# A change to a kernel

A Trainium2 kernel in Tile. Each change is traced through the code before it is run; then its result is given, and at the end why.

## The inputs

From the reference program:

~~~python
kernel_name = 'mk_adaln_ffn_d1_seqx_r2_d1fd78'
~~~

The reference program's inputs, by name, type and shape:

~~~text
x: float32 [8, 512, 1024]
cond_2048: float32 [8, 1024]
L0_cond_Wq: float32 [512, 512]
L0_cond_Wk: float32 [512, 512]
L0_cond_Wv: float32 [512, 512]
L0_cond_b: float32 [1]
L0_ffn_weight: int8 [1024, 1024]
L0_ffn_w_scale: float32 [1024, 1]
L0_ffn_bias: float32 [1024]
~~~

## The kernel

This version passes the check below.

~~~python
import math
from contextlib import ExitStack
import concourse.bass as bass
import concourse.tile as tile
from concourse import mybir
from concourse.masks import make_identity
from concourse._compat import with_exitstack
F32 = mybir.dt.float32
F16 = mybir.dt.float16
BF = mybir.dt.bfloat16
I8 = mybir.dt.int8
I32 = mybir.dt.int32
F32R = mybir.dt.float32r
AF = mybir.ActivationFunctionType
ALU = mybir.AluOpType
AX = mybir.AxisListType
PSUM = bass.MemoryType.PSUM
P = 128
DH = 32
HG = P // DH
HALF = 512
NEG = 1e30
HIGH = 3.0e38
ROUND = 12582912.0
EPS = 1e-7
@with_exitstack
def kernel_body(
    ctx: ExitStack,
    tc: tile.TileContext,
    x: bass.AP,
    cond: bass.AP,
    condT: bass.AP,
    wqT: bass.AP,
    wkT: bass.AP,
    wvT: bass.AP,
    att_b: bass.AP,
    w8T: bass.AP,
    w_scale: bass.AP,
    bias: bass.AP,
    out: bass.AP,
):
    nc = tc.nc
    B, C, T = x.shape
    N = out.shape[2]
    NG = C // P
    NT = T // P
    NH = T // HALF
    HN = HALF // P
    n_groups = B * NG
    n_halves = n_groups * NH
    n_steps = n_halves * NT
    SG = NH * NT
    UH = HG * HN
    SCALE = 1.0 / math.sqrt(DH)
    const = ctx.enter_context(tc.tile_pool(name="const", bufs=1))
    xpool = ctx.enter_context(tc.tile_pool(name="x", bufs=5))
    mpool = ctx.enter_context(tc.tile_pool(name="mask", bufs=2))
    qkpool = ctx.enter_context(tc.tile_pool(name="qk", bufs=2))
    stack = ctx.enter_context(tc.tile_pool(name="stack", bufs=4))
    epool = ctx.enter_context(tc.tile_pool(name="e", bufs=3))
    small = ctx.enter_context(tc.tile_pool(name="small", bufs=2))
    work = ctx.enter_context(tc.tile_pool(name="work", bufs=1))
    ps_s = ctx.enter_context(tc.tile_pool(name="ps_s", bufs=2, space=PSUM))
    ps_m = ctx.enter_context(tc.tile_pool(name="ps_m", bufs=1, space=PSUM))
    ps_av = ctx.enter_context(tc.tile_pool(name="ps_av", bufs=1, space=PSUM))
    ps_job = ctx.enter_context(tc.tile_pool(name="ps_job", bufs=1, space=PSUM))
    def bank(name, dtype=F32, shape=(P, HALF)):
        return ps_job.tile(list(shape), dtype, tag="job", name=name)
    x_sb = {}
    def load_x(b, c):
        x_sb[b, c] = xpool.tile([P, T], F32, tag="x", name=f"x_{b}_{c}")
        nc.sync.dma_start(x_sb[b, c], x[b, c * P : (c + 1) * P, :])
    w_qk = {}
    def load_w(i, which):
        cols = slice(i % NG * P, (i % NG + 1) * P)
        name, src = (("wq", wqT), ("wk", wkT))[which]
        w = const.tile([P, NG, P], F32, tag=name, name=f"{name}_{i}")
        nc.sync.dma_start(w, src[:, cols].rearrange("(c p) o -> p c o", p=P))
        w_qk[i, which] = w
    wv_sb = const.tile([P, NG, C], F32, tag="wv", name="wv")
    load_w(0, 0)
    load_x(0, 0)
    load_x(0, 1)
    nb = const.tile([P, 1], F32, tag="nb", name="nb")
    nc.sync.dma_start(nb, att_b[0].partition_broadcast(P))
    cT = const.tile([P, B, NT], F32, tag="cT", name="cT")
    nc.sync.dma_start(cT, condT)
    nc.vector.tensor_scalar(nb, nb, NEG, None, ALU.add)
    ident = const.tile([P, P], BF, tag="ident", name="ident")
    make_identity(nc, ident)
    ones_b = const.tile([P, P], BF, tag="ones_b", name="ones_b")
    nc.gpsimd.memset(ones_b, 1.0)
    ones_f = const.tile([P, DH], F32, tag="ones_f", name="ones_f")
    nc.gpsimd.memset(ones_f, 1.0)
    rounding = const.tile([P, 2], F32, tag="rounding", name="rounding")
    nc.gpsimd.memset(rounding[:, 0:1], ROUND)
    nc.gpsimd.memset(rounding[:, 1:2], -ROUND)
    parts = []
    for a in range(2):
        part = const.tile([P, HN, HG, DH], BF, tag=f"part{a}", name=f"part{a}")
        nc.gpsimd.memset(part, 0.0)
        parts.append(part)
    w8_sb = const.tile([P, NT, N], BF, tag="w8", name="w8_sb")
    ws_sb = const.tile([P, N], F32, tag="ws", name="ws_sb")
    bias_sb = const.tile([P, N], F32, tag="bias", name="bias_sb")
    def load_ffn():
        nc.sync.dma_start(ws_sb, w_scale[0].partition_broadcast(P))
        nc.sync.dma_start(bias_sb, bias[0].partition_broadcast(P))
        for k in range(NT):
            w8 = work.tile([P, N // 4], I32, tag=("o", "o16")[k % 2], name=f"w8raw_{k}")
            nc.sync.dma_start(w8, w8T[k * P : (k + 1) * P, :])
            nc.gpsimd.tensor_copy(w8_sb[:, k, :], w8.bitcast(I8))
    masks = {}
    def load_mask(b):
        raw = work.tile([P, T], F32, tag="xr", name=f"mask_{b}")
        nc.sync.dma_start(raw, cond[b].partition_broadcast(P))
        masks[b] = raw
    def prepare_mask(b):
        raw = masks[b]
        top = mpool.tile([P, 1], F32, tag="top", name=f"top_{b}")
        nc.vector.tensor_reduce(top, raw, AX.X, ALU.max)
        row = mpool.tile([P, T], BF, tag="row", name=f"row_{b}")
        nc.vector.tensor_scalar(row, raw, top, nb, ALU.subtract, ALU.mult)
        kbias = mpool.tile([P, NT], F32, tag="kbias", name=f"kbias_{b}")
        nc.vector.tensor_scalar(kbias, cT[:, b, :], top, nb, ALU.subtract, ALU.mult)
        masks[b] = row, top, kbias
    full = {}
    splits = {}
    def project(i, which, h, part):
        b, g = divmod(i, NG)
        name = "qk"[which]
        w = w_qk[i, which]
        cols = slice(h * HALF, (h + 1) * HALF)
        if part == 0:
            jobs[name] = bank(f"{name}ps_{i}_{h}")
        acc = jobs[name]
        for c in range(part * NG // 2, (part + 1) * NG // 2):
            nc.tensor.matmul(acc, w[:, c, :], x_sb[b, c][:, cols], start=(c == 0), stop=(c == NG - 1))
        if part == 0:
            return
        if h == 0:
            high = work.tile([P, T], F32R, tag=f"{name}h", name=f"{name}h_{i}")
            low = work.tile([P, T], F32R, tag=f"{name}l", name=f"{name}l_{i}")
            splits[i, which] = high, low
        high, low = splits[i, which]
        f = qkpool.tile([P, HALF], F32, tag=f"{name}{h}", name=f"{name}f_{i}_{h}")
        full[i, which, h] = f
        top = masks[b][1]
        for dst in (high[:, cols], f):
            if which == 0:
                nc.scalar.activation(dst, acc, AF.Copy, scale=top)
            else:
                nc.scalar.copy(dst, acc)
        def rest():
            if which == 0:
                nc.vector.scalar_tensor_tensor(
                    low[:, cols], acc, top, high[:, cols].bitcast(F32), ALU.mult, ALU.subtract
                )
            else:
                nc.vector.tensor_tensor(
                    low[:, cols], acc, high[:, cols].bitcast(F32), ALU.subtract
                )
        later.append(rest)
    v_sb = {}
    def project_v(i, h, part):
        b, g = divmod(i, NG)
        HK = NT // 2
        if part == 0:
            jobs["v"] = bank(f"vps_{i}_{h}", shape=(P, HK, P))
        if h == 0 and part == 0:
            v_sb[i] = work.tile([P, NT, P], F32, tag="v", name=f"v_{i}", bufs=2)
        acc = jobs["v"]
        for t in range(part * HK // 2, (part + 1) * HK // 2):
            k = h * HK + t
            for c in range(NG):
                nc.tensor.matmul(
                    acc[:, t, :],
                    x_sb[b, c][:, k * P : (k + 1) * P],
                    wv_sb[:, c, g * P : (g + 1) * P],
                    start=(c == 0),
                    stop=(c == NG - 1),
                )
        if part == 1:
            nc.scalar.copy(v_sb[i][:, h * HK : (h + 1) * HK, :], acc)
    stacks = {}
    def stack_head(i, j, which):
        order = ((0, 0, 1, 1), (0, 1, 0, 1))[which]
        high_low = splits[i, which]
        s = stack.tile([P, T], F32R, tag="qk"[which], name=f"{'qk'[which]}s_{i}_{j}")
        for a, part in enumerate(order):
            nc.sync.dma_start(
                s[a * DH : (a + 1) * DH, :].bitcast(F32),
                high_low[part][j * DH : (j + 1) * DH, :].bitcast(F32),
            )
        stacks[i, j, which] = s
    tops = {}
    def maxima(k):
        X, u = divmod(k, UH)
        i, h = divmod(X, NH)
        j, n = divmod(u, HN)
        q, kk = stacks[i, j, 0], stacks[i, j, 1]
        row = masks[i // NG][0]
        if u == 0:
            tops[X] = small.tile([P, HN, HG], F32, tag="tops", name=f"tops_{X}")
        acc = ps_m.tile([P, NH, HALF], F32, tag="m", name=f"mps_{k}")
        n0 = h * HN + n
        for a in range(NH):
            nc.tensor.matmul(
                acc[:, a, :],
                q[:, n0 * P : (n0 + 1) * P],
                kk[:, a * HALF : (a + 1) * HALF],
                start=True,
                stop=True,
            )
        rest = work.tile([P, T], BF, tag="rest", name=f"rest_{k}")
        nc.vector.tensor_tensor_reduce(
            out=rest,
            in0=acc.rearrange("p h t -> p (h t)"),
            in1=row,
            scale=-1.0,
            scalar=HIGH,
            op0=ALU.add,
            op1=ALU.min,
            accum_out=tops[X][:, n, j : j + 1],
        )
    shifts = {}
    def split_tops(X):
        left = tops.pop(X)
        part = parts[X % 2]
        for s in range(3):
            piece = part[:, :, :, s]
            nc.gpsimd.tensor_copy(piece, left)
            if s < 2:
                nc.gpsimd.tensor_tensor(left, left, piece, ALU.subtract)
    def place_tops(X):
        tr = bank(f"trps_{X}", BF, (P, HN, P))
        for n in range(HN):
            nc.tensor.transpose(tr[:, n, :], parts[X % 2][:, n].rearrange("p j r -> p (j r)"), ident)
        shifts[X] = small.tile([P, HN, P], BF, tag="shift", name=f"shift_{X}")
        nc.vector.tensor_copy(shifts[X], tr)
    exps = {}
    sums = {}
    def scores(s):
        X, kc = divmod(s, NT)
        i, h = divmod(X, NH)
        kbias = masks[i // NG][2]
        q = full[i, 0, h]
        kh, k0 = divmod(kc, HN)
        k = full[i, 1, kh]
        shift = shifts[X].rearrange("p n t -> p (n t)")
        accs = [ps_s.tile([P, 2, HALF], F32, tag="s", name=f"sps_{s}_{a}") for a in range(2)]
        for j in range(HG):
            r = slice(j * DH, (j + 1) * DH)
            nc.tensor.matmul(
                accs[j // 2][:, j % 2, :], ones_b[r, :], shift[r, :], start=True, stop=False
            )
        for j in range(HG):
            r = slice(j * DH, (j + 1) * DH)
            nc.tensor.matmul(
                accs[j // 2][:, j % 2, :],
                k[r, k0 * P : (k0 + 1) * P],
                q[r, :],
                start=False,
                stop=True,
            )
        e = epool.tile([P, HG, HALF], F32, tag="e", name=f"e_{s}")
        for a, acc in enumerate(accs):
            nc.scalar.activation(
                e[:, 2 * a : 2 * a + 2, :], acc, AF.Exp, bias=kbias[:, kc : kc + 1], scale=SCALE
            )
        exps[s] = e
    def add_up(s):
        X, kc = divmod(s, NT)
        if kc == 0:
            return
        if kc == 1:
            sums[X] = work.tile([P, HG, HALF], F32, tag="sum", name=f"sum_{X}", bufs=2)
        other = exps[s - 1] if kc == 1 else sums[X]
        pieces = HG if s % SG in (9, 15) else 1
        for a in range(pieces):
            js = slice(a * HG // pieces, (a + 1) * HG // pieces)
            nc.gpsimd.tensor_tensor(sums[X][:, js, :], other[:, js, :], exps[s][:, js, :], ALU.add)
    accs_av = {}
    ys = {}
    def product(s):
        X, kc = divmod(s, NT)
        i, h = divmod(X, NH)
        if kc == 0:
            accs_av[X] = ps_av.tile([P, HALF], F32, tag="av", name=f"av_{X}")
        for j in range(HG):
            r = slice(j * DH, (j + 1) * DH)
            nc.tensor.matmul(
                accs_av[X][r, :],
                v_sb[i][:, kc, r],
                exps[s][:, j, :],
                start=(kc == 0),
                stop=(kc == NT - 1),
            )
        if kc == NT - 1:
            if h == 0:
                ys[i] = work.tile([P, T], F32, tag="y", name=f"y_{i}", bufs=2)
            nc.scalar.copy(ys[i][:, h * HALF : (h + 1) * HALF], accs_av.pop(X))
    dens = {}
    def denominators(X):
        acc = bank(f"dps_{X}")
        for j in range(HG):
            nc.tensor.matmul(
                acc[j * DH : (j + 1) * DH, :], ones_f, sums[X][:, j, :], start=True, stop=True
            )
        del sums[X]
        dens[X] = work.tile([P, HALF], F32, tag="den", name=f"den_{X}")
        nc.vector.tensor_copy(dens[X], acc)
    def normalise(X, step):
        i, h = divmod(X, NH)
        d = dens[X]
        if step < HN:
            piece = d[:, step * P : (step + 1) * P]
            nc.vector.reciprocal(piece, piece)
        else:
            y = ys[i][:, h * HALF : (h + 1) * HALF]
            nc.vector.tensor_tensor(y, y, d, ALU.mult)
    quants = {}
    def quantise(i, step):
        y = ys[i]
        if step == 0:
            scale = small.tile([P, 1], F32, tag="scale", name=f"scale_{i}")
            nc.vector.tensor_reduce(scale, y, AX.X, ALU.max, apply_absolute_value=True)
            nc.vector.tensor_scalar(scale, scale, EPS, 1.0 / 127.0, ALU.max, ALU.mult)
            inv = small.tile([P, 1], F32, tag="inv", name=f"inv_{i}")
            nc.vector.reciprocal(inv, scale)
            quants[i] = inv, scale
        elif step == 1:
            nc.scalar.activation(y, y, AF.Identity, bias=rounding[:, 0:1], scale=quants[i][0])
        else:
            qt = work.tile([P, T], BF, tag="qt", name=f"qt_{i}")
            nc.scalar.activation(qt, y, AF.Identity, bias=rounding[:, 1:2])
            del ys[i]
            quants[i] = qt, quants[i][1]
    outs = {}
    def turn(i):
        qt, scale = quants.pop(i)
        tr = bank(f"qtps_{i}", BF, (P, NT, P))
        for k in range(NT):
            nc.tensor.transpose(tr[:, k, :], qt[:, k * P : (k + 1) * P], ident)
        qT = work.tile([P, NT, P], BF, tag="qT", name=f"qT_{i}")
        nc.vector.tensor_scalar(qT, tr, -128.0, 127.0, ALU.max, ALU.min)
        outs[i] = qT, scale
    def linear(i, h):
        b, g = divmod(i, NG)
        if h == 0:
            xr = work.tile([P, T], F32, tag="xr", name=f"xr_{i}")
            nc.sync.dma_start(xr, x[b, g * P : (g + 1) * P, :])
            o = work.tile([P, N], F32, tag="o", name=f"o_{i}")
            o16 = work.tile([P, N], F16, tag="o16", name=f"o16_{i}")
            outs[i] += xr, o, o16
        qT, scale, xr, o, o16 = outs[i]
        cols = slice(h * HALF, (h + 1) * HALF)
        acc = bank(f"fps_{i}_{h}")
        for k in range(NT):
            nc.tensor.matmul(acc, qT[:, k, :], w8_sb[:, k, cols], start=(k == 0), stop=(k == NT - 1))
        def rest():
            nc.vector.scalar_tensor_tensor(
                o[:, cols], acc, scale, ws_sb[:, cols], ALU.mult, ALU.mult
            )
        def finish():
            nc.gpsimd.tensor_tensor(o16[:, cols], o[:, cols], bias_sb[:, cols], ALU.add)
            nc.gpsimd.tensor_tensor(o[:, cols], o16[:, cols], xr[:, cols], ALU.add)
            if h == NH - 1:
                nc.sync.dma_start(out[b, g * P : (g + 1) * P, :], o)
                del outs[i]
        later.append(rest)
        next_step.append(finish)
    ctx.enter_context(
        tc.manual_schedule(
            engines={
                mybir.EngineType.PE,
                mybir.EngineType.DVE,
                mybir.EngineType.Activation,
                mybir.EngineType.Pool,
            }
        )
    )
    jobs = {}
    later = []
    next_step = []
    def flush(items):
        while items:
            items.pop(0)()
    LEAD = 1
    Q0 = 13 - 2 * SG
    def group(i):
        return 0 <= i < n_groups
    def half(X):
        return 0 <= X < n_halves
    def before_units(i, slot):
        if slot == 6 and group(i - 1):
            denominators(2 * i - 1)
        if slot == 12 and group(i):
            denominators(2 * i)
        if slot in (7, 15):
            X = 2 * i + (1 if slot == 7 else 2)
            if half(X):
                place_tops(X)
    def between_units(i, slot):
        if slot in (13, 14) and group(i + 2):
            project(i + 2, 0, 0, slot - 13)
        if slot in (0, 1) and group(i + 1):
            project(i + 1, 0, 1, slot)
        if 2 <= slot < 6 and group(i + 1):
            h, part = divmod(slot - 2, 2)
            project(i + 1, 1, h, part)
        if 8 <= slot < 12 and group(i + 1):
            h, part = divmod(slot - 8, 2)
            project_v(i + 1, h, part)
        if slot == 15 and group(i - 1):
            turn(i - 1)
        if slot in (6, 12) and group(i - 2):
            linear(i - 2, slot // 12)
    def after_units(i, slot):
        if 6 <= slot <= 10 and group(i - 1):
            normalise(2 * i - 1, slot - 6)
        if slot >= 12 and group(i):
            normalise(2 * i, slot - 12)
        if slot == 0 and group(i - 1):
            normalise(2 * i - 2, 4)
        if 11 <= slot <= 13 and group(i - 1):
            quantise(i - 1, slot - 11)
        if group(i + 1):
            b, g = divmod(i + 1, NG)
            if slot in (1, 2, 4, 6):
                stack_head(i + 1, (slot + 1) // 2 if slot > 1 else 0, 0)
            if slot in (5, 6):
                stack_head(i + 1, slot - 5, 1)
                if slot == 6:
                    stack_head(i + 1, 2, 1)
                    stack_head(i + 1, 3, 1)
            if slot in (2, 6) and group(i + 2):
                load_w(i + 2, slot // 6)
            if g == NG - 2 and slot == 13 and b + 1 < B:
                load_mask(b + 1)
            if g == NG - 1 and b + 1 < B:
                if slot == 1:
                    prepare_mask(b + 1)
                if slot == 7:
                    load_x(b + 1, 0)
                if slot == 11:
                    for c in range(1, NG):
                        load_x(b + 1, c)
    load_mask(0)
    load_x(0, 2)
    load_x(0, 3)
    load_w(0, 1)
    prepare_mask(0)
    for s in range(Q0, n_steps):
        i, slot = divmod(s, SG)
        if s >= 0:
            scores(s)
        if s >= 1:
            product(s - 1)
        late = s % NT == NT - 1
        if late and half((s + 1) // NT):
            split_tops((s + 1) // NT)
        flush(next_step)
        if late and s >= 1:
            add_up(s - 1)
        if s >= 0 and s % NT != NT - 2:
            add_up(s)
        before_units(i, slot)
        k = 2 * (s + NT + LEAD)
        if 0 <= k < n_halves * UH:
            maxima(k)
        between_units(i, slot)
        if 0 <= k < n_halves * UH:
            maxima(k + 1)
        flush(later)
        after_units(i, slot)
        if s == 8 - SG:
            load_ffn()
        if s == 3 - SG:
            nc.sync.dma_start(wv_sb, wvT.rearrange("(c p) o -> p c o", p=P))
    last = n_groups - 1
    product(n_steps - 1)
    normalise(2 * last, 4)
    denominators(2 * last + 1)
    for h in range(NH):
        linear(last - 1, h)
        flush(later)
        flush(next_step)
    for step in range(5):
        normalise(2 * last + 1, step)
    for step in range(3):
        quantise(last, step)
    turn(last)
    for h in range(NH):
        linear(last, h)
        flush(later)
        flush(next_step)
def kernel(
    x,
    cond_2048,
    L0_cond_Wq,
    L0_cond_Wk,
    L0_cond_Wv,
    L0_cond_b,
    L0_ffn_weight,
    L0_ffn_w_scale,
    L0_ffn_bias,
):
    import numpy as np
    import concourse.bacc as bacc
    from concourse.bass_utils import run_bass_kernel_spmd as run
    x = np.asarray(x)
    cond = np.asarray(cond_2048)
    B, C, T = x.shape
    n_out = np.asarray(L0_ffn_weight).shape[0]
    ins = {
        "x": x,
        "cond": cond,
        "condT": cond.reshape(B, T // P, P).transpose(2, 0, 1),
        "wqT": np.asarray(L0_cond_Wq).T,
        "wkT": np.asarray(L0_cond_Wk).T,
        "wvT": np.asarray(L0_cond_Wv).T,
        "att_b": np.asarray(L0_cond_b).reshape(1, 1),
        "w8T": np.ascontiguousarray(np.asarray(L0_ffn_weight).T).view(np.int32),
        "w_scale": np.asarray(L0_ffn_w_scale).reshape(1, n_out),
        "bias": np.asarray(L0_ffn_bias).reshape(1, n_out),
    }
    nc = bacc.Bacc("TRN2", target_bir_lowering=False, num_devices=1)
    arrays, args = {}, []
    for name, a in ins.items():
        a = np.ascontiguousarray(a)
        arrays[f"in_{name}"] = a
        args.append(
            nc.dram_tensor(
                f"in_{name}", a.shape, mybir.dt.from_np(a.dtype), kind="ExternalInput"
            ).ap()
        )
    args.append(nc.dram_tensor("out_0", (B, C, n_out), F32, kind="ExternalOutput").ap())
    with tile.TileContext(nc) as tc:
        kernel_body(tc, *args)
    r = run(nc, [arrays], core_ids=[0])
    return r.results[0]["out_0"]
~~~

## The check

Each version is built for the chip and then run in the instruction-level simulator with its race detector on. The run must end, and the outputs must be finite and agree with the reference within bounds. A version can fail by a data race, a semaphore race, a deadlock, NaN or inf, wrong values, a read of memory that it has not written, or a refusal by the build. The simulator fills memory that was never written with NaN and refuses most reads of bytes that still belong to an earlier tile. Tile gives a tile its slot at its first write; tiles of one tag take their slots in the order in which the code first writes them, while other ready work may be reordered; a deadlock over slots is found when the kernel is built.

## Change 1, to the kernel above

~~~diff
--- before.py
+++ after.py
@@ -51,6 +51,7 @@
     n_steps = n_halves * NT
     SG = NH * NT
     UH = HG * HN
+    NOT_SUMMED = 2
     SCALE = 1.0 / math.sqrt(DH)
     const = ctx.enter_context(tc.tile_pool(name="const", bufs=1))
     xpool = ctx.enter_context(tc.tile_pool(name="x", bufs=5))
@@ -64,7 +65,10 @@
     ps_m = ctx.enter_context(tc.tile_pool(name="ps_m", bufs=1, space=PSUM))
     ps_av = ctx.enter_context(tc.tile_pool(name="ps_av", bufs=1, space=PSUM))
     ps_job = ctx.enter_context(tc.tile_pool(name="ps_job", bufs=1, space=PSUM))
+    early = ["projections"]
     def bank(name, dtype=F32, shape=(P, HALF)):
+        if early[0] == "projections":
+            return ps_s.tile(list(shape), dtype, tag="s", name=name)
         return ps_job.tile(list(shape), dtype, tag="job", name=name)
     x_sb = {}
     def load_x(b, c):
@@ -115,15 +119,23 @@
         raw = work.tile([P, T], F32, tag="xr", name=f"mask_{b}")
         nc.sync.dma_start(raw, cond[b].partition_broadcast(P))
         masks[b] = raw
-    def prepare_mask(b):
-        raw = masks[b]
-        top = mpool.tile([P, 1], F32, tag="top", name=f"top_{b}")
-        nc.vector.tensor_reduce(top, raw, AX.X, ALU.max)
-        row = mpool.tile([P, T], BF, tag="row", name=f"row_{b}")
-        nc.vector.tensor_scalar(row, raw, top, nb, ALU.subtract, ALU.mult)
-        kbias = mpool.tile([P, NT], F32, tag="kbias", name=f"kbias_{b}")
-        nc.vector.tensor_scalar(kbias, cT[:, b, :], top, nb, ALU.subtract, ALU.mult)
-        masks[b] = row, top, kbias
+    def prepare_mask(b, step):
+        if step == 0:
+            raw = masks[b]
+            top = mpool.tile([P, 1], F32, tag="top", name=f"top_{b}")
+            nc.vector.tensor_reduce(top, raw, AX.X, ALU.max)
+            less = mpool.tile([P, 1], F32, tag="less", name=f"less_{b}")
+            nc.vector.tensor_scalar(less, top, -1.0, None, ALU.mult)
+            kbias = mpool.tile([P, NT], F32, tag="kbias", name=f"kbias_{b}")
+            nc.vector.tensor_scalar(kbias, cT[:, b, :], top, nb, ALU.subtract, ALU.mult)
+            row = mpool.tile([P, T], BF, tag="row", name=f"row_{b}")
+            masks[b] = row, top, kbias, raw, less
+        elif step == 1:
+            _, _, _, raw, less = masks[b]
+            nc.scalar.activation(raw, raw, AF.Identity, bias=less)
+        else:
+            row, _, _, raw, _ = masks[b]
+            nc.scalar.activation(row, raw, AF.Copy, scale=nb)
     full = {}
     splits = {}
     def project(i, which, h, part):
@@ -202,7 +214,8 @@
         row = masks[i // NG][0]
         if u == 0:
             tops[X] = small.tile([P, HN, HG], F32, tag="tops", name=f"tops_{X}")
-        acc = ps_m.tile([P, NH, HALF], F32, tag="m", name=f"mps_{k}")
+        pool, tag = (ps_s, "s") if early[0] and k % 3 else (ps_m, "m")
+        acc = pool.tile([P, NH, HALF], F32, tag=tag, name=f"mps_{k}")
         n0 = h * HN + n
         for a in range(NH):
             nc.tensor.matmul(
@@ -271,7 +284,7 @@
         exps[s] = e
     def add_up(s):
         X, kc = divmod(s, NT)
-        if kc == 0:
+        if kc == 0 or s >= n_steps - NOT_SUMMED:
             return
         if kc == 1:
             sums[X] = work.tile([P, HG, HALF], F32, tag="sum", name=f"sum_{X}", bufs=2)
@@ -303,11 +316,18 @@
     dens = {}
     def denominators(X):
         acc = bank(f"dps_{X}")
-        for j in range(HG):
-            nc.tensor.matmul(
-                acc[j * DH : (j + 1) * DH, :], ones_f, sums[X][:, j, :], start=True, stop=True
-            )
-        del sums[X]
+        terms = [sums.pop(X)]
+        if X == n_halves - 1:
+            terms += [exps[s] for s in range(n_steps - NOT_SUMMED, n_steps)]
+        for a, term in enumerate(terms):
+            for j in range(HG):
+                nc.tensor.matmul(
+                    acc[j * DH : (j + 1) * DH, :],
+                    ones_f,
+                    term[:, j, :],
+                    start=(a == 0),
+                    stop=(a == len(terms) - 1),
+                )
         dens[X] = work.tile([P, HALF], F32, tag="den", name=f"den_{X}")
         nc.vector.tensor_copy(dens[X], acc)
     def normalise(X, step):
@@ -343,7 +363,9 @@
         for k in range(NT):
             nc.tensor.transpose(tr[:, k, :], qt[:, k * P : (k + 1) * P], ident)
         qT = work.tile([P, NT, P], BF, tag="qT", name=f"qT_{i}")
-        nc.vector.tensor_scalar(qT, tr, -128.0, 127.0, ALU.max, ALU.min)
+        later.append(
+            lambda: nc.vector.tensor_scalar(qT, tr, -128.0, 127.0, ALU.max, ALU.min)
+        )
         outs[i] = qT, scale
     def linear(i, h):
         b, g = divmod(i, NG)
@@ -439,8 +461,8 @@
             if g == NG - 2 and slot == 13 and b + 1 < B:
                 load_mask(b + 1)
             if g == NG - 1 and b + 1 < B:
-                if slot == 1:
-                    prepare_mask(b + 1)
+                if slot < 3:
+                    prepare_mask(b + 1, slot)
                 if slot == 7:
                     load_x(b + 1, 0)
                 if slot == 11:
@@ -450,14 +472,23 @@
     load_x(0, 2)
     load_x(0, 3)
     load_w(0, 1)
-    prepare_mask(0)
+    for step in range(3):
+        prepare_mask(0, step)
     for s in range(Q0, n_steps):
         i, slot = divmod(s, SG)
+        if s == -NT - LEAD:
+            early[0] = "maxima"
+        if s == 0:
+            early[0] = None
         if s >= 0:
             scores(s)
+        k = 2 * (s + NT + LEAD)
+        units = 0 <= k < n_halves * UH
+        late = s % NT == NT - 1
+        if late and units:
+            maxima(k)
         if s >= 1:
             product(s - 1)
-        late = s % NT == NT - 1
         if late and half((s + 1) // NT):
             split_tops((s + 1) // NT)
         flush(next_step)
@@ -466,11 +497,10 @@
         if s >= 0 and s % NT != NT - 2:
             add_up(s)
         before_units(i, slot)
-        k = 2 * (s + NT + LEAD)
-        if 0 <= k < n_halves * UH:
+        if units and not late:
             maxima(k)
         between_units(i, slot)
-        if 0 <= k < n_halves * UH:
+        if units:
             maxima(k + 1)
         flush(later)
         after_units(i, slot)
@@ -480,17 +510,20 @@
             nc.sync.dma_start(wv_sb, wvT.rearrange("(c p) o -> p c o", p=P))
     last = n_groups - 1
     product(n_steps - 1)
+    denominators(2 * last + 1)
     normalise(2 * last, 4)
-    denominators(2 * last + 1)
-    for h in range(NH):
-        linear(last - 1, h)
-        flush(later)
-        flush(next_step)
     for step in range(5):
         normalise(2 * last + 1, step)
-    for step in range(3):
+    linear(last - 1, 0)
+    quantise(last, 0)
+    flush(later)
+    linear(last - 1, 1)
+    for step in range(1, 3):
         quantise(last, step)
+    flush(later)
+    flush(next_step)
     turn(last)
+    flush(later)
     for h in range(NH):
         linear(last, h)
         flush(later)
~~~

### Trace

1. The hunks in order.
   - `NOT_SUMMED = 2` adds a constant.
   - `early`/`bank`: job tiles come from `ps_s` tag "s" while `early[0] == "projections"`.
   - `prepare_mask(b, step)` is split in three; steps 1 and 2 run on ScalarE, with a new `mpool` tag "less".
   - `maxima`: some accumulators come from `ps_s` while `early[0]` is set.
   - `add_up` skips the last two steps; `denominators` adds `exps` of those steps by matmul.
   - `turn` defers the qT clamp to `later`.
   - The in-loop call of `prepare_mask` runs in slots 0 to 2, and the prologue runs all three steps.
   - The loop sets `early` and, on late steps, moves the first `maxima(k)` ahead of `product`.
   - The tail reorders `denominators`, `normalise`, `linear`, `quantise` and the flushes.

2. Sizes. `load_x(0, 0..3)` fits NG = 4. With T = 1024: NT = 8, NH = 2, HN = 4, SG = 16, UH = 16, Q0 = -19. PSUM: "s" is 2 slots of 2 banks, "m" 2 banks, "av" 1, "job" 1, so 8 banks, as before. A one-bank projection tile fits the two-bank slot.

3. Does the switch of `early` split a job across pools? The switch falls at s = -9, which is i = -1, slot 7. `project` for group 0 finishes its last part at slot 5, s = -11, and its drain is flushed in that step. `project_v(0, ...)` starts at slot 8 and takes "job". No tile crosses over, since `jobs[name]` keeps the tile anyway.

4. Early maxima: s = -9 gives k = 0 and 1; k = 0 takes `ps_m`, while k = 1 and k = 2 take `ps_s`. Each accumulator is read by its own `tensor_tensor_reduce`, issued directly afterwards on VectorE, and has no later reader. At s = 0 `early[0]` is None and `scores(0)` takes both "s" slots after those readers. No cycle arises there.

5. Mask. Step 0 writes `top`, `less` and `kbias`; step 1 writes `raw` in place as raw - top; step 2 writes `row` as that times `nb`. This is the old formula. `kbias` reads `cT`, not `raw`. The prologue runs all three before the loop. In the loop they run at slots 0 to 2, and the first use for the new batch is `project(i + 2, 0, 0, ...)` at slot 13 and its drain at slot 14, which reads `masks[b][1]`. Indices 0, 1 and 2 of the longer tuple still mean row, top and kbias. A per-partition pointer scale on a Copy already occurs with `scale=top`. This closes.

6. Late-step `maxima(k)` ahead of `split_tops`. For half X the units run over s = 8X-9 to 8X-2. At s = 8X-1, k = 16(X+1), so it creates `tops[X+1]`, while `tops[X]` is complete and still held; "tops" has bufs=2. `maxima(k + 1)` follows under `units`. Each unit is still issued once.

7. Denominators with exps. Let L = n_steps. The last half has kc = 0..7; `add_up` for kc = 1..5 runs, at L-3 last, and L-2 and L-1 are skipped. `sums` holds kc 0..5 and the matmuls add e of kc 6 and 7, so every term counts once. `epool` has 3 slots and no later tile of tag "e". Each j writes its own 32-partition quadrant. The Trainium skill's PSUM page confines a first matmul's bit clear to the bank and quadrants it writes, so the interleaved groups survive. This closes.

8. `turn` now defers the clamp. In the loop, slot 15 calls `turn`, and `flush(later)` follows in that step; the next `linear` for the group is at slot 6 of a later group. In the tail, `turn(last)` is followed by `flush(later)` and then `linear(last, h)`. The write of qT precedes its readers.

9. Tail, the swap of two lines. Before: `normalise(2 * last, 4)` then `denominators(2 * last + 1)`. After:
   `denominators(2 * last + 1)`
   `normalise(2 * last, 4)`.
   The tiles concerned are `dens[X] = work.tile([P, HALF], F32, tag="den", name=f"den_{X}")` in `work`, with `bufs=1` and no override. Can both den tiles be live together?

10. Follow den_{2·last}. At slot 12 of the last group `denominators(2 * i)` writes it. `if slot >= 12 and group(i): normalise(2 * i, slot - 12)` does steps 0 to 3 at slots 12 to 15. Step 4, the multiply `nc.vector.tensor_tensor(y, y, d, ALU.mult)`, would come at slot 0 of the next group, which the loop never reaches. So at loop exit it remains a pending reader of den_{2·last}, served only by the tail call.

11. Now den_{2·last+1}. Its first write is `nc.vector.tensor_copy(dens[X], acc)` inside `denominators(2 * last + 1)`. With one slot, it must wait until den_{2·last} is released, and a release depends on all accessors of the tile, the step-4 multiply included. That multiply comes after the copy in the code.

12. Could VectorE run the multiply first? `tc.manual_schedule` names `mybir.EngineType.DVE`, so VectorE keeps the code's order. The Trainium skill's PSUM page also states the VectorE queue is strict FIFO. The copy waits for the multiply's release, and the multiply stands behind the copy on the same engine. The cycle is closed. In earlier groups it does not occur: `normalise(2 * i - 2, 4)` at slot 0 precedes `denominators(2 * i - 1)` at slot 6, and slots 6 to 10 precede slot 12.

13. The remaining tail. `linear(last - 1, 0)` leaves its drain in `later`; `quantise(last, 0)` runs, and `flush(later)` drains the job bank before `linear(last - 1, 1)` writes it. Its drain and both finishes are flushed before `turn(last)`. These places are sound.

14. Weighing. The pool, mask, summation and clamp changes close. The "den" tag with one slot is certain on every schedule: the new tile's first write precedes the old tile's last read on the same in-order engine. The forecast is a slot deadlock, found when the kernel is built.

Verdict before the run: it deadlocks (chance of passing: 4 in 100).

### Result

The version deadlocked.

~~~text
DeadlockException: Deadlock detected!
Tile xr_31_21967 (needed by I-21968, InstDMACopy from kernel.py::374) is waiting for a slot of tag 'xr' of pool 'work' (bufs=1); all of that tag's slots are held by xr_30_21919.
Tile fps_30_0_21923 (needed by I-21924, InstMatmult from kernel.py::382) is waiting for a slot of tag 'job' of pool 'ps_job' (bufs=1); all of that tag's slots are held by dps_63_21898.
Tile den_63_21911 (needed by I-21912, InstTensorCopy from kernel.py::332) is waiting for a slot of tag 'den' of pool 'work' (bufs=1); all of that tag's slots are held by den_62_21808.
If the tiles on a line above must be live at the same time, raise bufs= for their tag or give some of them another tag.
  line 572, in kernel: with tile.TileContext(nc) as tc:
~~~

## Trying a fix

Steps 9 to 12 found it: den_63 waits for den_62's only slot, and the swapped tail calls put the last read of den_62 behind that copy. The fps_30_0 wait on dps_63 and the xr_31 wait on xr_30 follow. The multiply must come first.

~~~diff
--- before.py
+++ after.py
@@ -511,6 +511,6 @@
     last = n_groups - 1
     product(n_steps - 1)
+    normalise(2 * last, 4)
     denominators(2 * last + 1)
-    normalise(2 * last, 4)
     for step in range(5):
         normalise(2 * last + 1, step)
~~~

VectorE now issues the last multiply on den_62 before the copy into den_63, so the single slot is free in time; dps_63 then drains and the job and xr chains move on. No space is added. The other tail moves keep each bank's drain ahead of its next writer. The remaining risk is a fault in the mask or early PSUM changes that the deadlock hid, which a recount of their slots does not show. Chance of passing: 91 in 100.

The patched version passed the check.

The run confirms that the swapped tail calls made the slot cycle, and shows no further fault in the other hunks under this check; no hunk was tested alone, and the patched version was not run on a chip. The patch cures the fault. It gives up one line of the change, the den_63 copy ahead of the last multiply. A second buffer for "den" would be another place, at 2 KiB per partition, untested for space.

## Why change 1 failed

The deciding rule is the one-slot pool in the code: `work` has `bufs=1` and "den" overrides nothing, and the check states that a tile takes its slot at its first write. `manual_schedule` holds VectorE to the written order, so a last read written behind that first write cannot move ahead of it. Before the change the tail called `normalise(2 * last, 4)` first, as the loop does at slot 0, ahead of slot 6.

On a chip. The build stops while the instructions are being ordered, so no program exists and nothing reaches a chip.

The trace in hindsight. Steps 9 to 12 decided it, and the message confirms the den_62 and den_63 pair that they derived. The first result settled the slot cycle only, because the build stopped there.

To carry over. When calls are reordered under a manual schedule, find for each new tile the older tile of its tag whose slot it must take; with one slot that is the tile before it. Every use of the older tile, one left over from a loop included, must be able to finish without waiting for the new tile's first write. On the same engine, if the manual schedule lists it, it must stand ahead of that write in the code; on another engine it must not depend on anything that waits for that write, nor, if the schedule lists that engine, stand behind it.
